# A change to a kernel

A Trainium2 kernel in Tile. Each change is traced through the code before it is run; then its result is given, and at the end why.

## The inputs

The reference program's inputs, by name, type and shape:

~~~text
L0_attn_x: float32 [1, 2048, 512]
L0_attn_w_qkv: float32 [512, 1536]
L0_attn_w_out: float32 [512, 512]
L0_attn_q_gain: float32 [16]
L0_ffn_gate_w: float32 [512, 8]
L0_ffn_w_gate: float32 [8, 512, 352]
L0_ffn_w_up: float32 [8, 512, 352]
L0_ffn_w_down: float32 [8, 352, 512]
L0_ffn_sw_gate: float32 [512, 704]
L0_ffn_sw_up: float32 [512, 704]
L0_ffn_sw_down: float32 [704, 512]
~~~

## The kernel

This version passes the check below. Parts that the changes do not touch are left out, as marked.

~~~python
from contextlib import ExitStack
import numpy as np
import concourse.bass as bass
import concourse.tile as tile
from concourse import mybir
from concourse.masks import make_causal_mask, make_identity
from concourse._compat import with_exitstack
F32 = mybir.dt.float32
AF = mybir.ActivationFunctionType
ALU = mybir.AluOpType
AX = mybir.AxisListType
PSUM = bass.MemoryType.PSUM
P = 128
S = 2048
DM = 512
NH = 16
HD = 32
NC = DM // P
QB = 512
NB = S // QB
NT = S // P
TPB = QB // P
NE = 8
HE = 352
EPS_QK = 1e-6
EPS_LN = 1e-5
MASKED = -1e30
GAIN_MAX = 40.0
def rope_table():
    half = HD // 2
    inv_freq = np.float32(10000.0) ** (-np.arange(half, dtype=np.float32) / np.float32(half))
    theta = np.arange(S, dtype=np.float32)[:, None] * inv_freq[None, :]
# ... lines 33 to 39 stand in the diff
        tc.tile_pool(name="fconst", bufs=1) as fc,
        tc.tile_pool(name="f1", bufs=1) as f1,
        tc.tile_pool(name="f2", bufs=2) as f2,
        tc.tile_pool(name="f3", bufs=3) as f3,
        tc.tile_pool(name="fps_av", bufs=1, space=PSUM) as ps_av,
        ExitStack() as bank_pools,
    ):
        ones = fc.tile([P, 32], F32, name="ones")
        nc.gpsimd.memset(ones, 1.0)
        KV, Q, PR = 7, 4, 3
# ... lines 50 to 53 left out
        k_at = [carve(QB, TPB) for _ in range(KV)]
        v_at = [carve(QB, TPB) for _ in range(KV)]
        q_at = [carve(QB, 1)[:, 0, :] for _ in range(Q)]
        qk_at = [carve(2 * QB, TPB) for _ in range(2)]
        pr_at = [carve(4 * QB, 4) for _ in range(PR)]
# ... lines 59 to 61 left out
        def banks(phase, pairs, single):
            bank_pools.close()
            pools.clear()
            for kind, bufs in (("s", pairs), ("m", single)):
                if bufs:
                    pool = tc.tile_pool(name=f"fps_{kind}{phase}", bufs=bufs, space=PSUM)
                    pools[kind] = bank_pools.enter_context(pool)
        def psum(name):
            return pools["m"].tile([P, QB], F32, tag="m", name=name)
        due = {}
        now = [0]
        def later(k, what):
            due.setdefault(now[0] + k, []).append(what)
        def x_transposed(t):
            def step():
                pst = psum(f"fps_xT{t}")
                for c in range(NC):
                    nc.tensor.transpose(pst[:, c * P : (c + 1) * P], xs[t][:, c * P : (c + 1) * P], ident)
                nc.scalar.copy(xT[:, t, :], pst)
            return [step]
        def qkv(u, tl):
            g, b = divmod(u, NB)
            t = b * TPB + tl
            ps = []
            def part(cs):
                if not ps:
                    ps.append(psum(f"fps_qkv{u}_{tl}")[:, 0 : 3 * P].rearrange("p (s m) -> p s m", s=3))
                for c in cs:
                    nc.tensor.matmul(
                        ps[0],
# ... lines 92 to 96 left out
            def first():
                part((0, 1))
            def second():
                part((2, 3))
                nc.scalar.copy(qk_at[u % 2][:, tl, :].rearrange("p (s m) -> p s m", s=2), ps[0][:, 0:2, :])
                nc.scalar.copy(v_at[u % KV][:, tl, :], ps[0][:, 2, :])
                if tl == TPB - 1:
                    norm_rope(u)
            return [first, second]
        def norm_rope(u):
# ... lines 107 to 122 left out
            def lengths():
                nc.vector.tensor_reduce(rn, sq.rearrange("p (h d) -> p h d", d=HD), AX.X, ALU.add)
            seed = []
            def roots():
                seed.append(inv_sqrt_seed(nc, small, rn, EPS_QK, f"frn{u}"))
            def scale():
# ... lines 129 to 132 left out
            def rotate(i):
# ... lines 134 to 138 left out
                else:
                    nc.gpsimd.tensor_tensor(t1, tmp[:, 0], tmp[:, 1], ALU.subtract)
                    nc.vector.tensor_tensor(t2, tmp[:, 2], tmp[:, 3], ALU.add)
            steps = (squares, lengths, roots, scale, lambda: rotate(0), lambda: rotate(1))
            for what, k in zip(steps, (0, 0, 1, 1, 2, 2) if u < NB else (1, 2, 2, 3, 4, 5)):
                later(k, what)
            for s in range(2):
                shorts.append((now[0] + (3 if u < EARLY else 4 if u < NB else 7), qk_transposed(u, s), u))
        ready = set()
        EARLY = 2
        def qk_transposed(u, s):
            def step():
                psr = psum(f"fps_qkT{u}_{s}")
                for tl in range(TPB):
                    nc.tensor.transpose(
                        psr[:, tl * P : (tl + 1) * P], qk_at[u % 2][:, tl, s * P : (s + 1) * P], ident
                    )
                dst = q_at[u % Q] if s == 0 else k_at[u % KV].rearrange("p t m -> p (t m)")
                if s == 0 and u < EARLY:
                    nc.vector.tensor_copy(dst, psr)
                else:
                    nc.scalar.copy(dst, psr)
                ready.add((u, s))
            return step
# ... lines 163 to 166 left out
        def project(t):
            ps = []
            def part(gs):
                if not ps:
                    ps.append(psum(f"fps_o{t}"))
                for g in gs:
                    nc.tensor.matmul(
                        ps[0], xs[t][:, g * P : (g + 1) * P], wo_sb[:, g, :], start=(g == 0), stop=(g == NC - 1)
                    )
            def first():
                part((0, 1))
            def second():
                part((2, 3))
                r = res.pop(t)
                nc.vector.tensor_tensor(r, ps[0], r, ALU.add)
                stats = small.tile([P, 6], F32, tag="ln_stats", name=f"fstats{t}")
                nc.vector.bn_stats(stats, r)
                mv = small.tile([P, 2], F32, tag="ln_mv", name=f"fmv{t}")
                nc.vector.bn_aggr(mv, stats)
                seed = []
                last = now[0] + 1 >= NU
                def normed():
                    rstd = small.tile([P, 1], F32, tag="ln_rstd", name=f"frstd{t}")
                    if last:
                        inv_sqrt(nc, small, rstd, mv[:, 1:2], EPS_LN, f"fln{t}")
                    else:
                        inv_sqrt_step(nc, small, rstd, mv[:, 1:2], EPS_LN, seed[0], f"fln{t}")
                    nc.vector.tensor_scalar(xs[t], r, mv[:, 0:1], rstd, ALU.subtract, ALU.mult)
                    nc.sync.dma_start(x1d[t * P : (t + 1) * P, :], xs[t])
                    shorts.append((now[0] + (1 if last else 3), gate_transposed(t), None))
# ... lines 197 to 200 left out
                else:
                    later(1, lambda: seed.append(inv_sqrt_seed(nc, small, mv[:, 1:2], EPS_LN, f"fln{t}")))
                    later(2, normed)
            return [first, second]
        def gate_transposed(t):
            def step():
                psx = psum(f"fps_x1T{t}")
                for c in range(NC):
                    nc.tensor.transpose(psx[:, c * P : (c + 1) * P], xs[t][:, c * P : (c + 1) * P], ident)
                x1T = x1T_at[t]
                nc.scalar.copy(x1T, psx)
                x1T_done(t, x1T)
                if t % TPB == TPB - 1:
                    shorts.insert(0, (now[0] + 1, gates(t // TPB), None))
            return step
        def gates(b):
            def back(by_e):
                def step():
                    pl = psum(f"fps_logits{b}")[:, 0:P]
                    nc.tensor.transpose(pl, by_e, ident)
# ... lines 221 to 223 left out
                return step
            def step():
                pg = psum(f"fps_gate{b}")[:, 0:P]
# ... lines 227 to 238 left out
            return step
# ... lines 240 to 249 left out
        def scores(n):
# ... lines 251 to 253 left out
            pss[n] = [pools["s"].tile([P, 2, QB], F32, tag="s", name=f"fps_s{n}_{j}") for j in range(2)]
# ... lines 255 to 263 left out
        def exps(n, j):
            off = offset(n)
            nc.scalar.activation(
                pr_at[n % PR][:, 2 * j : 2 * j + 2, off:], pss[n][j][:, :, off:], AF.Exp, bias=neg_gmax
# ... lines 268 to 276 left out
        def sums(n):
# ... lines 278 to 282 left out
            if kt == 1:
                accs[g, b] = f2.tile([P, 4, QB], F32, tag="acc", name=f"facc{g}_{b}")
            shares = ((nc.vector, slice(0, 3)), (nc.gpsimd, slice(3, 4)))
            for eng, hs in shares if kt < b * TPB else ((nc.vector, slice(0, 4)),):
                acc = first = accs[g, b][:, hs, :]
                if kt == 1:
                    first = pr_at[(n - 1) % PR][:, hs, :]
                    if off:
                        eng.tensor_copy(acc[:, :, 0:off], first[:, :, 0:off])
                eng.tensor_tensor(acc[:, :, off:], first[:, :, off:], pr[:, hs, off:], ALU.add)
        def values(n):
# ... lines 294 to 296 left out
            if kt == 0:
                avs[g, b] = ps_av.tile([P, QB], F32, tag="av", name=f"fps_av{g}_{b}")
# ... lines 299 to 306 left out
            if kt == TPB * b + TPB - 1:
                y = f2.tile([P, QB], F32, tag="y", name=f"fy{g}_{b}")
                nc.scalar.copy(y, avs.pop((g, b)))
                ends.append((now[0] + 1, normalize(g, b, y)))
        def normalize(g, b, y):
            def step():
                pm = psum(f"fps_sum{g}_{b}")
# ... lines 314 to 317 left out
                den = accs.pop((g, b))[:, 3, :]
                rec = f1.tile([P, QB], F32, tag="rec", name=f"frec{g}_{b}")
# ... lines 320 to 325 left out
                nc.scalar.activation(rec, rec, AF.Exp, scale=-1.0)
                later(1, lambda: refine(rec, den))
            def refine(rec, den):
                nc.vector.tensor_tensor(den, den, rec, ALU.mult)
                nc.vector.scalar_tensor_tensor(rec, den, -2.0, rec, ALU.add, ALU.mult)
# ... lines 331 to 341 left out
            return step
        x1T_at = [x1T_kept[:, t * DM : (t + 1) * DM] for t in range(NT // 2)]
# ... lines 344 to 352 left out
        def long_step(n):
            if not queue or not may_start(queue[0][0], n):
                return False
            for step in queue.pop(0)[1]:
                step()
            if not read and (not queue or queue[0][0] is None):
                read.append(n)
                x_is_read()
            return True
        def short_step(n):
            for i, (at, step, u) in enumerate(shorts):
                if at <= n and (u is None or u < Q or n > last_of[u - Q]):
                    del shorts[i]
                    step()
                    return True
            return False
        def end_step(n):
            if ends and ends[0][0] <= n:
                ends.pop(0)[1]()
        def values_before(n):
            while pending and pending[0] < n:
                values(pending.pop(0))
        with tc.manual_schedule():
            tiles = [(u, tl) for u in range(NB) for tl in range(TPB)]
            def tile_step(i):
                if i > 0 and i + 2 < NT:
                    x_transposed(i + 2)[0]()
                for step in qkv(*tiles[i]):
                    step()
                if i == 0:
                    x_transposed(1)[0]()
# ... lines 384 to 389 stand in the diff
                for what in due.pop(now[0], []):
                    what()
                for _ in range(2):
                    short_step(now[0])
            for u in range(NB, NC * NB):
                for tl in range(TPB):
                    queue.append((u, qkv(u, tl)))
            fillers = more_pieces(psum, [mem[:, i * QB : i * QB + W] for i in (31, 32)])
            n = 0
            while n < NU or pending or queue or shorts or ends or due:
# ... lines 400 to 402 left out
                elif n == NU:
                    banks(2, 0, 7)
                if n < NU:
                    g, b, kt = units[n]
                    if kt == 0:
                        assert {(g * NB + b, 0)} <= ready, (n, g, b)
                    if kt == b * TPB:
                        assert {(g * NB + b, 1)} <= ready, (n, g, b)
# ... lines 411 to 413 left out
                    pending.append(n)
# ... lines 415 to 418 left out
                if n < NT - EARLY * TPB:
# ... lines 420 to 422 left out
                    for what in due.pop(n, []):
                        what()
                    short_step(n)
                elif n < NU:
# ... lines 427 to 434 left out
                    elif not long_step(n):
                        values_before(n)
                    for what in due.pop(n, []):
                        what()
                else:
                    long_step(n)
                    long_step(n)
                    values_before(n)
                    end_step(n)
                    for what in due.pop(n, []):
                        what()
                    if n - NU in (0, 5, 6, 7):
                        fillers.pop(0)()
                    short_step(n)
                    short_step(n)
# ... lines 450 to 456 stand in the diff
I32 = mybir.dt.int32
BF16 = mybir.dt.bfloat16
GW = 2 * NC * HE
DW = 3 * DM
DOWNS = NE * GW
def load_first(nc, dst, g_src, u_src):
    n = NC * HE
    nc.sync.dma_start(dst[:, 0:n].rearrange("p (c h) -> p c h", c=NC), g_src.rearrange("(c p) h -> p c h", p=P))
    nc.sync.dma_start(dst[:, n : 2 * n].rearrange("p (c h) -> p c h", c=NC), u_src.rearrange("(c p) h -> p c h", p=P))
def load_down(nc, dst, d_src):
    full = HE // P
    d = dst.rearrange("p (c m) -> p c m", c=3)
    nc.sync.dma_start(d[:, 0:full, :], d_src[0 : full * P, :].rearrange("(c p) m -> p c m", p=P))
    nc.sync.dma_start(d[0 : HE - full * P, full, :], d_src[full * P : HE, :])
def inv_sqrt(nc, pool, dst, src, eps, name):
    n = src.shape[-1]
    y = pool.tile([P, n], F32, tag=f"is_y{n}", name=f"{name}_y")
    w = pool.tile([P, n], F32, tag=f"is_w{n}", name=f"{name}_w")
    nc.vector.tensor_scalar(src, src, eps, None, ALU.add)
    nc.vector.tensor_scalar(y.bitcast(I32), src.bitcast(I32), -0.5, float(0x5F3759DF), ALU.mult, ALU.add)
    for i in range(3):
        nc.vector.tensor_tensor(w, src, y, ALU.mult)
        nc.vector.scalar_tensor_tensor(w, w, -0.5, y, ALU.mult, ALU.mult)
        nc.vector.scalar_tensor_tensor(dst if i == 2 else y, w, 1.5, y, ALU.add, ALU.mult)
def inv_sqrt_seed(nc, pool, src, eps, name):
    n = src.shape[-1]
    y = pool.tile([P, n], F32, tag=f"is_y{n}", name=f"{name}_y")
    nc.scalar.activation(y, src, AF.Ln, bias=eps)
    nc.scalar.activation(y, y, AF.Exp, scale=-0.5)
    return y
def inv_sqrt_step(nc, pool, dst, src, eps, y, name):
    n = src.shape[-1]
    w = pool.tile([P, n], F32, tag=f"is_w{n}", name=f"{name}_w")
    nc.vector.scalar_tensor_tensor(w, src, eps, y, ALU.add, ALU.mult)
    nc.vector.scalar_tensor_tensor(w, w, -0.5, y, ALU.mult, ALU.mult)
    nc.vector.scalar_tensor_tensor(dst, w, 1.5, y, ALU.add, ALU.mult)
def shared_parts(shared):
    full = 2 * HE // P * P
    cut = lambda lo, n, c: shared[:, lo : lo + n].rearrange("p (c h) -> p c h", c=c)
    n = NC * full
    return cut(0, n, NC), cut(n, n, NC), cut(2 * n, NC * P, NC), cut(2 * n + NC * P, (full // P + 1) * DM, full // P + 1)
def load_shared_expert(nc, shared, sw_gate, sw_up, sw_down):
    wg, wu, wm, wd = shared_parts(shared)
# ... lines 500 to 509 left out
CH = (2 * HE + P - 1) // P
BT = 2
W = BT * P
def hidden(a):
    return a.rearrange("p (c m) -> p c m", c=CH)
def shared_up_piece(nc, shared, x, hid, j, psum, act):
    wg, wu, wm, _ = shared_parts(shared)
    x = x.rearrange("p (t c m) -> p t c m", t=BT, c=NC)
    def product(tag, w, lo):
        ps = psum(tag)
        for c in range(NC):
            nc.tensor.matmul(
                ps.rearrange("p (t m) -> p t m", t=BT),
# ... lines 523 to 526 left out
            )
        return ps
    if j < CH - 1:
        pg = product("g", wg, j * P)
        nc.scalar.activation(act, pg, AF.Silu)
        pu = product("u", wu, j * P)
        nc.vector.tensor_tensor(hid[:, j, :], pu, act, ALU.mult)
    else:
        half = P // 2
        pm = product("u", wm, 0)
# ... lines 537 to 543 stand in the diff
        for t in range(NT):
            pst = ps_gl.tile([P, DM], F32, tag="x", name=f"ps_glT{t}")
            for c in range(NC):
                nc.tensor.transpose(pst[:, c * P : (c + 1) * P], xs[t][:, c * P : (c + 1) * P], ident)
            x1T = x1T_place(t)
            nc.scalar.copy(x1T, pst)
            x1T_done(t, x1T)
            pg = ps_gl.tile([P, NE], F32, tag="g", name=f"ps_gl{t}")
            for c in range(NC):
                nc.tensor.matmul(pg, x1T[:, c * P : (c + 1) * P], gw[:, c, 0:NE], start=(c == 0), stop=(c == NC - 1))
            nc.vector.tensor_copy(logits[:, t, :], pg)
def sparse_moe(tc, big, shared, xs, ident, logits, w_gate, w_up, w_down, x1d, x1Td, x1T_kept, yd, accd, out):
# ... lines 556 to 558 left out
    with (
        tc.tile_pool(name="mconst", bufs=1) as mc,
        tc.tile_pool(name="m1", bufs=1) as m1,
        tc.tile_pool(name="m2", bufs=2) as m2,
        tc.tile_pool(name="m4", bufs=4) as m4,
        tc.tile_pool(name="m5", bufs=5) as m5,
        tc.tile_pool(name="ps_x", bufs=1, space=PSUM) as ps_x,
        tc.tile_pool(name="ps_gu", bufs=2, space=PSUM) as ps_gu,
        tc.tile_pool(name="ps_h", bufs=1, space=PSUM) as ps_h,
        tc.tile_pool(name="ps_d", bufs=2, space=PSUM) as ps_d,
    ):
        ones = mc.tile([P, P], F32, name="mones")
        nc.gpsimd.memset(ones, 1.0)
        taken = [DOWNS + (NE - 4) * DW]
        def lent(n):
            taken[0] += n
            return big[:, taken[0] - n : taken[0]]
        hid_lent = [hidden(lent(CH * W)) for _ in range(2)]
        lent_early = lent(2 * P)
        last_down = big[:, DOWNS + (NE - 1) * DW :]
        at_tile_size = 2 * NT * NTILES
        before = last_down[:, at_tile_size : at_tile_size + P]
        nc.gpsimd.affine_select(before, ones, [[1, P]], ALU.is_gt, 0.0, base=0, channel_multiplier=-1)
# ... lines 582 to 589 left out
        nc.gpsimd.iota(places_i, [[1, P]], base=0, channel_multiplier=0)
        places = lent_early[:, 0:P]
        nc.vector.tensor_copy(places, places_i)
        row_i = m1.tile([P, 1], I32, name="row_i")
        nc.gpsimd.iota(row_i, [[0, 1]], base=0, channel_multiplier=1)
        row = mc.tile([P, 1], F32, name="row_number")
        nc.vector.tensor_copy(row, row_i)
        tile_no = places[:, 0:NT]
        at_place = big[:, (NE - 1) * GW :][:, 0 : NT * P].bitcast(BF16).rearrange("p (k t m) -> p k t m", k=2, t=NT)
        at_tile = last_down[:, 0:at_tile_size].bitcast(BF16)
# ... lines 600 to 613 stand in the diff
        def wide(a):
            return a.unsqueeze(2).to_broadcast([P, NT, NE])
        def reduced(src, op, name):
            r = mc.tile([P, NT], F32, name=name)
            nc.vector.tensor_reduce(r, src, AX.X, op)
            return r
        nc.vector.tensor_tensor(sc, logits, wide(reduced(logits, ALU.max, "lmax")), ALU.subtract)
        nc.scalar.activation(sc, sc, AF.Exp)
        rsum = mc.tile([P, NT], F32, name="rsum")
        nc.vector.reciprocal(rsum, reduced(sc, ALU.add, "lsum"))
        nc.vector.tensor_tensor(sc, sc, wide(rsum), ALU.mult)
        blank = m5.tile([P, DM], F32, tag="row", name="blank")
# ... lines 626 to 629 left out
        for k in range(2):
# ... lines 631 to 634 left out
            nc.vector.tensor_tensor(hot, rank, wide(reduced(hot, ALU.max, f"first{k}")), ALU.is_equal)
            if k == 0:
                nc.vector.scalar_tensor_tensor(sc, hot, -4.0, sc, ALU.mult, ALU.add)
            hots.append(hot)
            tops.append(top)
# ... lines 640 to 642 left out
        nc.vector.tensor_tensor(both, by_e[0], by_e[1], ALU.add)
# ... lines 644 to 654 left out
        slot, start = (lent(2 * NT).rearrange("p (k t) -> p k t", k=2) for _ in range(2))
        def place():
# ... lines 657 to 659 left out
            nc.vector.tensor_tensor_scan(
                upto_flat, chain.rearrange("p e t -> p (e t)"), tot, 0.0, ALU.mult, ALU.add
            )
            up_i = m1.tile([P, NE], I32, name="up_i")
            nc.vector.tensor_scalar(up_i, upto[:, :, NT - 1], float(P - 1), None, ALU.add)
            pos = upto
            nc.vector.tensor_tensor(upto_flat, pc[:, 0, :], upto_flat, ALU.add)
            nc.vector.tensor_tensor(upto_flat, upto_flat, tot, ALU.subtract)
# ... lines 668 to 672 left out
            nc.vector.tensor_tensor_scan(ends, ones[:, 0:NE], whole, 0.0, ALU.mult, ALU.add)
            first = m1.tile([P, NE], F32, name="first_slot")
            nc.vector.tensor_tensor(first, ends, whole, ALU.subtract)
            nc.vector.tensor_tensor(pos, pos, first.unsqueeze(2).to_broadcast([P, NE, NT]), ALU.add)
# ... lines 677 to 679 left out
            for k in range(2):
                mine = chain
                nc.vector.tensor_tensor(mine, pos, by_e[k], ALU.mult)
                nc.vector.tensor_reduce(slot[:, k, :], mine.rearrange("p e t -> p t e"), AX.X, ALU.add)
# ... lines 684 to 687 left out
            nc.vector.tensor_tensor(slot, slot, start, ALU.subtract)
            past = m5.tile([P, DM], F32, tag="row", name="past")[:, 0 : NTILES * (NE - 1)]
# ... lines 690 to 697 left out
            nc.vector.tensor_reduce(expert, past, AX.X, ALU.add)
            for k, width in enumerate((GW, DW)):
# ... lines 700 to 716 left out
        def locate():
# ... lines 718 to 729 left out
            nc.vector.tensor_tensor(rows_of, pl[:, 0:NTILES], tiles_of, ALU.add)
        def load_routed(kind, e):
            if kind == "gu":
                load_first(nc, big[:, e * GW : (e + 1) * GW], w_gate[e], w_up[e])
            else:
                load_down(nc, big[:, DOWNS + e * DW : DOWNS + (e + 1) * DW], w_down[e])
        HALF = NT // 2
        NBL = NT // BT
        wd = shared_parts(shared)[3]
        hids, held = {}, {}
        def block_of_x(b):
            if b < NBL // 2:
                a = x1T_kept[:, b * BT * DM : (b + 1) * BT * DM]
            else:
                n = b - NBL // 2
                a = spare[:, 0 : BT * DM] if n == 0 else big[:, (n - 1) * BT * DM : n * BT * DM]
            return a
        def read_block(b):
            n = b - NBL // 2
# ... lines 749 to 755 stand in the diff
                return hid_lent[b % 2]
            return hidden(big[:, (3 * BT * DM + b % 2 * CH * W) :][:, 0 : CH * W])
        def shared_up(b, j):
            name = f"s{b}_{j}"
            def psum(tag):
                return ps_gu.tile([P, W], F32, tag=tag, name=f"ps_{tag}{name}")
            act = m2.tile([P, HE], F32, tag="h", name=f"act{name}")[:, 0:W]
            shared_up_piece(nc, shared, block_of_x(b), hid_of(b), j, psum, act)
        def shared_down(b, done):
            hid = hid_of(b)
            pds = [ps_d.tile([P, DM], F32, tag="d", name=f"ps_ds{b * BT + tl}") for tl in range(BT)]
            for tl, pd in enumerate(pds):
                for j in range(CH - 1):
                    nc.tensor.matmul(
                        pd, hid[:, j, tl * P : (tl + 1) * P], wd[:, j, :], start=(j == 0), stop=False
                    )
            for tl, pd in enumerate(pds):
                rows = slice(tl * P // 2, (tl + 1) * P // 2)
                nc.tensor.matmul(
                    pd, hid[rows, CH - 1, tl * P : (tl + 1) * P], wd[rows, CH - 1, :], start=False, stop=True
                )
            for tl, pd in enumerate(pds):
                done(b * BT + tl, pd)
        DIRECT = 2 * BT
        def row_of(t):
            if t < DIRECT:
                held[t] = xs[t]
            else:
                held[t] = m5.tile([P, DM], F32, tag="row", name=f"x1_{t}")
                nc.sync.dma_start(held[t], x1d[t * P : (t + 1) * P, :])
        def first_done(t, pd):
            x1 = held.pop(t)
            acc = m5.tile([P, DM], F32, tag="row", name=f"acc{t}") if t < DIRECT else x1
            nc.vector.tensor_tensor(acc, pd, x1, ALU.add)
            nc.sync.dma_start(accd[t * P : (t + 1) * P, :], acc)
# ... lines 791 to 793 left out
            r = m5.tile([P, DM], F32, tag="row", name=f"rows{i}")
# ... lines 795 to 797 left out
        def transposed(i):
            src = fetched.pop(i)
            pst = ps_x.tile([P, NC, P], F32, tag="x", name=f"ps_xT{i}")
            for c in range(NC):
                nc.tensor.transpose(pst[:, c, :], src[:, c * P : (c + 1) * P], ident)
            xT = m2.tile([P, NC, P], F32, tag="xT", name=f"xT{i}")
            nc.any.tensor_copy(xT, pst)
            return xT
        def hidden_transposed(i, h):
            ph = ps_h.tile([P, NHC, P], F32, tag="h", name=f"ps_hT{i}")
            for c, w in enumerate(widths):
                nc.tensor.transpose(ph[:w, c, :], h[:, c * P : c * P + w], ident)
            hT = m2.tile([P, NHC, P], F32, tag="hT", name=f"hT{i}")
# ... lines 811 to 813 left out
        def down(i, hT, at_d):
            pd = ps_d.tile([P, DM], F32, tag="d", name=f"ps_dr{i}")
            for c, w in enumerate(widths):
                nc.tensor.matmul(
                    pd,
                    hT[:w, c, :],
                    big[:w, bass.ds(at_d + (DOWNS + c * DM), DM)],
                    start=(c == 0),
                    stop=(c == NHC - 1),
                )
# ... lines 824 to 842 stand in the diff
        def early_rows(t):
            with_experts(t, held[t])
# ... lines 845 to 855 stand in the diff
            downs = lambda *es: [("d", e) for e in es]
            loads = {
                (1, 0): gus(0, 1, 2),
                (1, 1): gus(4, 5),
                (1, 2): gus(6, 3),
                (2, 0): downs(0, 3, 5),
                (2, 4): gus(7) + downs(6, 7),
                (3, 0): downs(1, 4),
                (3, 5): downs(2),
            }
            for tl in range(BT):
# ... lines 867 to 873 stand in the diff
                            row_of(b * BT + tl)
                    for load in loads.get((b, j), ()):
                        load_routed(*load)
                    if (b, j) == (1, 3):
                        count()
                        place()
                    if (b, j) in ((1, 4), (2, 0)):
                        place_choice(b - 1)
                    if (b, j) == (2, 3):
# ... lines 883 to 886 left out
            shared_down(NBL // 2 - 1, first_done)
            read_block(NBL // 2)
            def routed(todo, first_xT):
                prev, xT = None, first_xT
                for i in todo:
                    if i + 3 in todo:
                        fetch(i + 3)
                    at_e, at_d = (
                        nc.tensor.value_load(table[0:1, k, i : i + 1], min_val=0, max_val=(NE - 1) * width)
                        for k, width in enumerate((GW, DW))
                    )
                    for kind, at in (("g", 0), ("u", NC * HE)):
                        ps = ps_gu.tile([P, HE], F32, tag=kind, name=f"ps_{kind}r{i}")
                        for c in range(NC):
                            nc.tensor.matmul(
                                ps,
                                xT[:, c, :],
                                big[:, bass.ds(at_e + (at + c * HE), HE)],
# ... lines 905 to 907 left out
                        if kind == "g":
                            h = m2.tile([P, HE], F32, tag="h", name=f"h{i}")
                            nc.scalar.activation(h, ps, AF.Silu)
# ... lines 911 to 914 left out
                        else:
                            nc.vector.tensor_tensor(h, ps, h, ALU.mult)
# ... lines 917 to 920 left out
                return prev
            prev = routed(range(USUAL), xT)
            shared_up(NBL // 2, 0)
            hT = hidden_transposed(prev[0], prev[1])
            down(prev[0], hT, prev[2])
        needed = nc.values_load(more, min_val=0, max_val=1, skip_runtime_bounds_check_because="it is a comparison")
        with tc.If(needed > 0), in_order():
            for i in range(USUAL, NTILES):
                fetch(i)
# ... lines 930 to 941 stand in the diff
                        shared_up(b, j)
# ... lines 943 to 954 stand in the diff
        tc.tile_pool(name="aconst2", bufs=1) as ac,
        tc.tile_pool(name="pp", bufs=6) as pp,
        tc.tile_pool(name="ps_s", bufs=5, space=PSUM) as ps_s,
        tc.tile_pool(name="ps_av", bufs=1, space=PSUM) as ps_av,
        tc.tile_pool(name="ps_m", bufs=2, space=PSUM) as ps_m,
    ):
        mask = ac.tile([P, P], F32, name="mask")
        make_causal_mask(nc, mask, MASKED)
        kT, vn = ([
# ... lines 964 to 970 left out
        def qkv(t):
            b, tl = divmod(t, TPB)
            pst = ps_m.tile([P, QB], F32, tag="m", name=f"ps_xT{t}")
            for c in range(NC):
                nc.tensor.transpose(pst[:, c * P : (c + 1) * P], xs[t][:, c * P : (c + 1) * P], ident)
# ... lines 976 to 978 left out
            for s in range(3):
                psq = ps_m.tile([P, QB], F32, tag="m", name=f"ps_qkv{t}_{s}")
# ... lines 981 to 988 left out
                dst = qk[:, s * DM : (s + 1) * DM] if s < 2 else vn[b][:, tl, :]
                nc.scalar.copy(dst, psq)
# ... lines 991 to 993 left out
            nc.vector.tensor_reduce(rn, sq.rearrange("p (h d) -> p h d", d=HD), AX.X, ALU.add)
            nc.gpsimd.tensor_scalar(rn, rn, EPS_QK, None, ALU.add)
            nc.gpsimd.tensor_tensor(rn, rn, pow_mh, ALU.pow)
# ... lines 997 to 1011 left out
            nc.gpsimd.tensor_tensor(t1, tmp[:, 0], tmp[:, 1], ALU.subtract)
            nc.gpsimd.tensor_tensor(t2, tmp[:, 2], tmp[:, 3], ALU.add)
            qks[t] = qk
        def qk_transposed(t):
            b, tl = divmod(t, TPB)
            qk = qks.pop(t)
            qTs[t] = turn(6 * DM, 3, t, DM).rearrange("p (c m) -> p c m", c=NC)
            for s, dst in ((0, qTs[t]), (1, kT[b][:, :, tl * P : (tl + 1) * P])):
                psr = ps_m.tile([P, NC, P], F32, tag="m", name=f"ps_qkT{t}_{s}")
                for g in range(NC):
                    at = s * DM + g * P
                    nc.tensor.transpose(psr[:, g, :], qk[:, at : at + P], ident)
                nc.vector.tensor_copy(dst, psr)
        sums, yT, avs = {}, {}, {}
        def probabilities(t, g, i):
            b, tl = divmod(t, TPB)
            r = slice(32 * i, 32 * i + 32)
            if i == 0:
                sums[t, g] = small.tile([P, 4, NB], F32, tag="sums", name=f"sums{t}_{g}")
            mx = small.tile([P, NB], F32, tag="mx", name=f"mx{t}_{g}_{i}")
            st = []
            for j in range(b + 1):
                w = QB if j < b else (tl + 1) * P
                ps = ps_s.tile([P, QB], F32, tag="s", name=f"ps_s{t}_{g}_{i}_{j}")
                nc.tensor.matmul(
                    ps[:, :w], qTs[t][r, g, :], kT[j][r, g, :w], start=True, stop=(j < b)
                )
                if j == b:
                    nc.tensor.matmul(ps[:, w - P : w], ident, mask, start=False, stop=True)
                nc.vector.tensor_reduce(
                    mx[:, j : j + 1], ps[:, :w], AX.X, ALU.max, negate=(b == 0)
                )
                st.append((ps, w))
            negmax = mx[:, 0:1]
            if b > 0:
                nm = small.tile([P, 1], F32, tag="nm", name=f"nm{t}_{g}_{i}")
# ... lines 1048 to 1050 left out
            for j, (ps, w) in enumerate(st):
                e = pp.tile([P, QB], F32, tag="p", name=f"p{t}_{g}_{i}_{j}")
                nc.scalar.activation(
                    e[:, :w], ps[:, :w], AF.Exp, bias=negmax, accum_out=sums[t, g][:, i, j : j + 1]
                )
                pr.append((e, w))
            return t, g, i, pr
        def values(t, g, i, pr):
            b, tl = divmod(t, TPB)
            h = 4 * g + i
            if i == 0:
                avs[t, g] = ps_av.tile([P, P], F32, tag="av", name=f"ps_av{t}_{g}")
            av = avs[t, g]
            for j, (e, w) in enumerate(pr):
                pm = ps_m.tile([P, QB], F32, tag="m", name=f"ps_pT{t}_{g}_{i}_{j}")
                for at in range(0, w, P):
                    nc.tensor.transpose(pm[:, at : at + P], e[:, at : at + P], ident)
                pT = pp.tile([P, QB], F32, tag="pT", name=f"pT{t}_{g}_{i}_{j}")
# ... lines 1069 to 1081 left out
            sm = sums.pop((t, g))
            rec = small.tile([P, 4], F32, tag="rec", name=f"rec{t}_{g}")
            if b > 0:
                nc.vector.tensor_reduce(rec, sm[:, :, : b + 1], AX.X, ALU.add)
# ... lines 1086 to 1088 left out
            wide = small.tile([P, 4, HD], F32, tag="wide", name=f"wide{t}_{g}")
            nc.gpsimd.tensor_copy(wide, rec.unsqueeze(2).to_broadcast([P, 4, HD]))
            pm = ps_m.tile([P, QB], F32, tag="m", name=f"ps_rec{t}_{g}")
            nc.tensor.transpose(pm[:, 0:P], wide.rearrange("p h d -> p (h d)"), ident)
            recT = small.tile([P, P], F32, tag="recT", name=f"recT{t}_{g}")
            nc.any.tensor_copy(recT, pm[:, 0:P])
            nc.vector.tensor_tensor(yT[t][:, g, :], avs.pop((t, g)), recT, ALU.mult)
        def project(t):
            y = yT.pop(t)
# ... lines 1098 to 1100 left out
            nc.vector.tensor_tensor(xs[t], po, xs[t], ALU.add)
            layer_norm(xs[t], xs[t])
# ... lines 1103 to 1137 left out
    sw_down: bass.AP,
    rope: bass.AP,
    out: bass.AP,
):
    nc = tc.nc
    const = ctx.enter_context(tc.tile_pool(name="const", bufs=1))
    small = ctx.enter_context(tc.tile_pool(name="small", bufs=4))
    nc.scalar.preload_act_table_set("natural_log_exp_and_others")
    ident = const.tile([P, P], F32, name="ident")
# ... lines 1147 to 1152 stand in the diff
    taken = [NE * EW]
    def carve(n):
        taken[0] -= n
        return big[:, taken[0] : taken[0] + n]
    xa = carve(NT * DM).rearrange("p (t m) -> p t m", t=NT)
    xs = [xa[:, t, :] for t in range(NT)]
    dram = ctx.enter_context(tc.tile_pool(name="dram", bufs=1, space=bass.MemoryType.DRAM))
    x1d = dram.tile([S, DM], F32, name="x1d")
    x1Td = dram.tile([P, NT // 2 * DM], F32, name="x1Td")
    yd = dram.tile([NTILES * P, DM], F32, name="yd")
    accd = dram.tile([S // 2, DM], F32, name="accd")
    x1T_kept = big[:, DOWNS : DOWNS + NT // 2 * DM]
    def x1T_done(t, a):
        n = t - NT // 2
        if n >= 0:
            nc.sync.dma_start(x1Td[:, n * DM : (n + 1) * DM], a)
    def layer_norm(dst, src):
        stats = small.tile([P, 6], F32, tag="ln_stats", name="ln_stats")
        nc.vector.bn_stats(stats, src)
        mv = small.tile([P, 2], F32, tag="ln_mv", name="ln_mv")
        nc.vector.bn_aggr(mv, stats)
        rstd = small.tile([P, 1], F32, tag="ln_rstd", name="ln_rstd")
# ... lines 1175 to 1187 stand in the diff
        gain = ac.tile([P, NH], F32, name="gain")
        nc.sync.dma_start(gain, q_gain.partition_broadcast(P))
        wq_sb = [carve(3 * DM) for _ in range(NC)]
        def load_x(b):
            for t in range(b * TPB, (b + 1) * TPB):
                nc.sync.dma_start(xs[t], x[0, t * P : (t + 1) * P, :])
        def load_w(g, queues=(nc.sync,)):
            cols = slice(g * P, (g + 1) * P)
            for c in range(NC):
# ... lines 1197 to 1216 left out
        mem = big[:, 0 : taken[0]]
# ... lines 1218 to 1220 left out
        nc.vector.tensor_reduce(neg_gmax, gabs, AX.X, ALU.max, negate=True)
        small_gain = ac.tile([P, 1], F32, name="small_gain")
        nc.vector.tensor_scalar(small_gain, neg_gmax, -GAIN_MAX, None, ALU.is_ge)
        choice = ac.tile([P, 1], mybir.dt.int32, name="choice")
        nc.vector.tensor_copy(choice, small_gain)
        bounded = nc.values_load(
            choice[0:1, 0:1], min_val=0, max_val=1, skip_runtime_bounds_check_because="it is a comparison"
        )
        with tc.If(bounded > 0) as branch:
# ... lines 1230 to 1236 stand in the diff
            load_shared()
            def x1T_place(t):
                n = t if t < NT // 2 else t % 4
# ... lines 1240 to 1246 stand in the diff
                    piece()
    sparse_moe(tc, big, shared, xs, ident, logits, w_gate, w_up, w_down, x1d, x1Td, x1T_kept, yd, accd, out)
_INS = [
    "L0_attn_x",
    "L0_attn_w_qkv",
    "L0_attn_w_out",
    "L0_attn_q_gain",
    "L0_ffn_gate_w",
    "L0_ffn_w_gate",
# ... lines 1256 to 1262 left out
def kernel(**inputs):
# ... lines 1264 to 1272 left out
    for name, a in given.items():
        arrays[f"in_{name}_dram"] = a
        args.append(
            nc.dram_tensor(f"in_{name}_dram", a.shape, _mybir.dt.from_np(a.dtype), kind="ExternalInput").ap()
        )
    for i, (shape, dtype) in enumerate(_OUTS):
        dt = _mybir.dt.from_np(_np.dtype(dtype))
        args.append(nc.dram_tensor(f"out_{i}_dram", shape, dt, kind="ExternalOutput").ap())
# ... lines 1281 to 1285 left out
~~~

## The check

Each version is built for the chip and then run in the instruction-level simulator with its race detector on. The run must end, and the outputs must be finite and agree with the reference within bounds. A version can fail by a data race, a semaphore race, a deadlock, NaN or inf, wrong values, a read of memory that it has not written, or a refusal by the build. The simulator fills memory that was never written with NaN and refuses most reads of bytes that still belong to an earlier tile. Tile gives a tile its slot at its first write; tiles of one tag take their slots in the order in which the code first writes them, while other ready work may be reordered; a deadlock over slots is found when the kernel is built. The race detector takes semaphore waits and drains, with what follows from them, as order. Queue order serves between TensorE's matmuls and transposes, except in the row-tile case below; on another engine it does not order a compute instruction's write after an earlier compute instruction's read, whatever the distance. It also counts as data races, when nothing orders them, two engines on one PSUM bank and 32-partition quadrant, reads included; two matmuls from different row tiles of one tiling mode into one bank and quadrant; and two Pool instructions in which different Q7 cores both read or both write the same 16 partitions, the cores being counted from each operand's start partition. A wait on an engine's compute instruction covers its earlier compute instructions. Most reads of SBUF or PSUM bytes last written under another tensor's name are refused, padding included.

## Change 1, to the kernel above

~~~diff
--- before.py
+++ after.py
@@ -33,7 +33,7 @@
     return np.concatenate([np.cos(theta), np.sin(theta)], axis=1).astype(np.float32)
 def fast_attention(
     tc, mem, xT, xa, x, x1d, wq_sb, wo_sb, gain, rope_sb, gw, logits, ident, neg_gmax, small, x_is_read,
-    x1T_kept, x1T_done, more_pieces,
+    x1T_kept, x1T_done, more_pieces, keep_busy,
 ):
     nc = tc.nc
     with (
@@ -384,6 +384,7 @@
                     x_transposed(2)[0]()
             banks(0, 2, 3)
             x_transposed(0)[0]()
+            keep_busy(psum("fps_busy"), 6)
             for i in range(EARLY * TPB):
                 now[0] = i - EARLY * TPB
                 tile_step(i)
@@ -450,7 +451,8 @@
                     if n - NU in (1, 2):
                         fillers.pop(0)()
                 n += 1
-            assert not fillers
+            while fillers:
+                fillers.pop(0)()
 EW = 2 * NC * HE + 3 * DM
 NTILES = (2 * S + NE * (P - 1)) // P
 USUAL = 2 * S // P + NE // 2
@@ -537,7 +539,7 @@
         nc.scalar.activation(act[half:, :], pm[:half, :], AF.Silu)
         nc.vector.tensor_tensor(hid[0:half, j, 0:P], pm[half:, 0:P], act[half:, 0:P], ALU.mult)
         nc.vector.tensor_tensor(hid[half:, j, P:], pm[half:, P:], act[half:, P:], ALU.mult)
-HID0 = 5 * GW
+HIDS = 5 * GW, DOWNS + 5 * DW
 def gate_logits(tc, xs, gw, logits, ident, x1T_place, x1T_done):
     nc = tc.nc
     with tc.tile_pool(name="ps_gl", bufs=2, space=PSUM) as ps_gl:
@@ -600,14 +602,6 @@
         at_tile = at_tile.rearrange("p (k t d i) -> p k t d i", k=2, t=NT, d=2)
         rows_of = mc.tile([P, NTILES], I32, name="rows_of")
         spare = m1.tile([P, CH * W], F32, name="spare")
-        def layer_norm(dst, src, name):
-            stats = m2.tile([P, 6], F32, tag="ln_stats", name=f"stats{name}")
-            nc.vector.bn_stats(stats, src)
-            mv = m2.tile([P, 2], F32, tag="ln_mv", name=f"mv{name}")
-            nc.vector.bn_aggr(mv, stats)
-            rstd = m2.tile([P, 1], F32, tag="ln_rstd", name=f"rstd{name}")
-            inv_sqrt(nc, m2, rstd, mv[:, 1:2], EPS_LN, f"ln{name}")
-            nc.vector.tensor_scalar(dst, src, mv[:, 0:1], rstd, ALU.subtract, ALU.mult)
         def by_expert(name):
             return lent(NT * NE).rearrange("p (t e) -> p t e", t=NT)
         sc = by_expert("sc")
@@ -749,7 +743,7 @@
             nc.sync.dma_start(block_of_x(b), x1Td[:, n * BT * DM : (n + 1) * BT * DM])
         def hid_of(b):
             if b == 0:
-                return hidden(big[:, HID0 : HID0 + CH * W])
+                return hidden(big[:, HIDS[0] : HIDS[0] + CH * W])
             if b == NBL // 2 - 1:
                 return hidden(spare[:, :])
             if b < NBL // 2:
@@ -824,19 +818,37 @@
             y = m4.tile([P, DM], F32, tag="y", name=f"y{i}")
             nc.any.tensor_copy(y, pd)
             nc.sync.dma_start(yd[i * P : (i + 1) * P, :], y)
-        def with_experts(t, acc):
+        brought = {}
+        def bring(t):
             for k in range(2):
                 y = m4.tile([P, DM], F32, tag="y", name=f"y{k}_{t}")
                 nc.gpsimd.indirect_dma_start(
                     y, None, yd, bass.IndirectOffsetOnAxis(ap=slot_i[:, k, t : t + 1], axis=0)
                 )
+                brought[t, k] = y
+        def with_experts(t, acc):
+            for k in range(2):
+                y = brought.pop((t, k))
                 nc.vector.scalar_tensor_tensor(acc, y, tops[k][:, t : t + 1], acc, ALU.mult, ALU.add)
-        def finish(t, acc):
-            layer_norm(acc, acc, t)
+        norm_at = big[:, 3 * GW : 3 * GW + 5 * NT].rearrange("p (i t) -> p i t", i=5)
+        norms = lambda i, t, n=1: norm_at[:, i, t : t + n]
+        scalings = []
+        def statistics(t, acc):
+            stats = m2.tile([P, 6], F32, tag="ln_stats", name=f"stats{t}")
+            nc.vector.bn_stats(stats, acc)
+            nc.vector.bn_aggr(norm_at[:, 0:2, t], stats)
+        def roots(t, n):
+            nc.gpsimd.tensor_scalar(norms(2, t, n), norms(1, t, n), EPS_LN, None, ALU.add)
+            nc.gpsimd.tensor_tensor(norms(2, t, n), norms(2, t, n), norms(4, t, n), ALU.pow)
+            nc.gpsimd.tensor_tensor(norms(3, t, n), norms(0, t, n), norms(2, t, n), ALU.mult)
+            nc.gpsimd.tensor_scalar(norms(3, t, n), norms(3, t, n), -1.0, None, ALU.mult)
+        def scaled(t, acc):
+            nc.scalar.activation(acc, acc, AF.Identity, bias=norms(3, t), scale=norms(2, t))
             nc.sync.dma_start(out[0, t * P : (t + 1) * P, :], acc)
         def read_rows(b):
             for t in range(b * BT, (b + 1) * BT):
                 row_of(t)
+        def read_old(b):
             for t in range(b * BT - HALF, (b + 1) * BT - HALF):
                 held[t] = m5.tile([P, DM], F32, tag="row", name=f"old{t}")
                 nc.sync.dma_start(held[t], accd[t * P : (t + 1) * P, :])
@@ -845,11 +857,29 @@
         def old_rows(t):
             acc = held.pop(t)
             with_experts(t, acc)
-            finish(t, acc)
+            statistics(t, acc)
+            roots(t, 1)
+            scalings.append((step[0] + 1, lambda: scaled(t, acc)))
         def second_done(t, pd):
             acc = held.pop(t)
             nc.vector.tensor_tensor(acc, pd, acc, ALU.add)
-            finish(t, acc)
+            statistics(t, acc)
+            if t % BT == BT - 1:
+                roots(t - 1, 2)
+            scalings.append((step[0] + 1, lambda: scaled(t, acc)))
+        def last_done(t, pd):
+            acc = held.pop(t)
+            nc.vector.tensor_tensor(acc, pd, acc, ALU.add)
+            statistics(t, acc)
+            scalings.append(acc)
+            if t < NT - 1:
+                return
+            roots(t - 1, 2)
+            one, two = scalings
+            nc.scalar.activation(one, one, AF.Identity, bias=norms(3, t - 1), scale=norms(2, t - 1))
+            nc.scalar.dma_start(out[0, (t - 1) * P : t * P, :], one)
+            nc.vector.tensor_scalar(two, two, norms(0, t), norms(2, t), ALU.subtract, ALU.mult)
+            nc.sync.dma_start(out[0, t * P : (t + 1) * P, :], two)
         in_order = lambda: tc.manual_schedule(engines={mybir.EngineType.PE, mybir.EngineType.SP})
         with in_order():
             gus = lambda *es: [("gu", e) for e in es]
@@ -867,7 +897,8 @@
                 row_of(tl)
             for b in range(1, NBL // 2):
                 for j in range(CH):
-                    shared_up(b, j)
+                    if (b, j) != (1, 0):
+                        shared_up(b, j)
                     if j == 0:
                         shared_down(b - 1, first_done)
                         for tl in range(BT):
@@ -930,12 +961,15 @@
             last = routed(range(USUAL, NTILES), transposed(USUAL))
             hT = hidden_transposed(last[0], last[1])
             down(last[0], hT, last[2])
-        with in_order():
+        ET = mybir.EngineType
+        step = [0]
+        with tc.manual_schedule(engines={ET.PE, ET.SP, ET.DVE, ET.Pool, ET.Activation}):
+            nc.gpsimd.memset(norm_at[:, 4, :], -0.5)
             work = {}
             for b in range(NBL // 2, NBL):
                 first = b * BT
-                work[b] = [lambda t=first + k: early_rows(t) for k in range(BT)]
-                work[b] += [lambda t=first - HALF + k: old_rows(t) for k in range(BT)]
+                work[b] = [(old_rows, first - HALF + k) for k in range(BT)]
+                work[b] += [(early_rows, first + k) for k in range(BT)]
             for b in range(NBL // 2, NBL):
                 for j in range(CH):
                     if (b, j) != (NBL // 2, 0):
@@ -943,12 +977,22 @@
                     if j == 0:
                         if b > NBL // 2:
                             shared_down(b - 1, second_done)
-                        read_rows(b)
+                        read_old(b)
                         if b + 1 < NBL:
                             read_block(b + 1)
-                    elif work[b]:
-                        work[b].pop(0)()
-            shared_down(NBL - 1, second_done)
+                    while scalings and scalings[0][0] <= step[0]:
+                        scalings.pop(0)[1]()
+                    if j == 1:
+                        read_rows(b)
+                    if j >= 2:
+                        add, t = work[b][j - 2]
+                        add(t)
+                    if j < len(work[b]):
+                        bring(work[b][j][1])
+                    step[0] += 1
+            while scalings:
+                scalings.pop(0)[1]()
+            shared_down(NBL - 1, last_done)
 def general_attention(tc, mem, more, x1d, xs, wq_sb, wo_sb, gain, rope_sb, ident, pow_mh, layer_norm, small):
     nc = tc.nc
     with (
@@ -1147,6 +1191,11 @@
     make_identity(nc, ident)
     pow_mh = const.tile([P, 32], F32, name="pow_mh")
     nc.gpsimd.memset(pow_mh, -0.5)
+    def keep_busy(ps, n):
+        for _ in range(n):
+            nc.tensor.matmul(ps[:, 0:P], ident, ident, start=True, stop=True)
+    with tc.tile_pool(name="ps_busy", bufs=1, space=PSUM) as ps_busy:
+        keep_busy(ps_busy.tile([P, P], F32, name="busy"), 16)
     big = const.tile([P, NE * EW], F32, name="big")
     shared = const.tile([P, 2 * EW], F32, name="shared")
     logits = const.tile([P, NT, NE], F32, name="logits")
@@ -1175,13 +1224,14 @@
         nc.gpsimd.tensor_scalar(rstd, mv[:, 1:2], EPS_LN, None, ALU.add)
         nc.gpsimd.tensor_tensor(rstd, rstd, pow_mh[:, 0:1], ALU.pow)
         nc.vector.tensor_scalar(dst, src, mv[:, 0:1], rstd, ALU.subtract, ALU.mult)
-    def first_block(psum, acts):
-        def piece(j):
+    def first_pieces(psum, acts):
+        def piece(b, j):
             return lambda: shared_up_piece(
-                nc, shared, x1T_kept[:, 0 : BT * DM], hidden(big[:, HID0 : HID0 + CH * W]), j,
-                lambda tag: psum(f"ps_{tag}s0_{j}")[:, 0:W], acts[j % 2],
+                nc, shared, x1T_kept[:, b * BT * DM : (b + 1) * BT * DM],
+                hidden(big[:, HIDS[b] : HIDS[b] + CH * W]), j,
+                lambda tag: psum(f"ps_{tag}s{b}_{j}")[:, 0:W], acts[j % 2],
             )
-        return [piece(j) for j in range(CH)]
+        return [piece(0, j) for j in range(CH)] + [piece(1, 0)]
     def load_shared():
         load_shared_expert(nc, shared, sw_gate, sw_up, sw_down)
     with tc.tile_pool(name="aconst", bufs=1) as ac, tc.tile_pool(name="asmall", bufs=3) as asmall:
@@ -1230,7 +1280,7 @@
             xT = shared[:, 0 : NT * DM].rearrange("p (t m) -> p t m", t=NT)
             fast_attention(
                 tc, mem, xT, xa, x, x1d, wq_sb, wo_sb, gain, rope_sb, gw, logits, ident, neg_gmax, asmall, load_shared,
-                x1T_kept, x1T_done, first_block,
+                x1T_kept, x1T_done, first_pieces, keep_busy,
             )
         with branch.Else():
             general_attention(tc, mem, shared, x1d, xs, wq_sb, wo_sb, gain, rope_sb, ident, pow_mh, layer_norm, asmall)
@@ -1240,7 +1290,7 @@
                 return (x1T_kept if t < NT // 2 else mem)[:, n * DM : (n + 1) * DM]
             gate_logits(tc, xs, gw, logits, ident, x1T_place, x1T_done)
             with tc.tile_pool(name="ps_first", bufs=4, space=PSUM) as ps_first:
-                for piece in first_block(
+                for piece in first_pieces(
                     lambda name: ps_first.tile([P, QB], F32, tag="f", name=name),
                     [mem[:, i * QB : i * QB + W] for i in (31, 32)],
                 ):
~~~

### Trace

1. The diff, in order.
- `fast_attention` gains `keep_busy`. One "m" PSUM tile, `fps_busy`, takes 6 matmuls after `x_transposed(0)`.
- `while fillers` replaces the assert; there are now 7 fillers.
- `HIDS` adds `DOWNS + 5 * DW` for block 1.
- The MoE `layer_norm` and its `ln_mv`, `ln_rstd` tiles go.
- `with_experts` splits into `bring` (tag "y", 4 slots) and the add.
- `norm_at` is `big[:, 3*GW : 3*GW+80]`; `statistics`, `roots`, `scaled`, `last_done` are new.
- `read_rows` splits in two (tag "row", 5 slots).
- `shared_up(1, 0)` is skipped in the MoE.
- The tail is ordered by hand on five engines, with a new step order.
- 16 matmuls run in a `ps_busy` pool at the start. `first_pieces` makes the 7 pieces for both attention branches.

2. `keep_busy`: `nc.tensor.matmul(ps[:, 0:P], ident, ident, start=True, stop=True)`. The operands are SBUF fp32, the output 128 columns, within one bank. `make_identity(nc, ident)` writes `ident` earlier, so the matmul is given a wait. Each matmul starts its own group, so no old bits count. In `banks(0, 2, 3)` the banks are 1 + 4 + 3 = 8, unchanged. `fps_busy` takes an "m" slot with no reader, so its release follows its last matmul, and later tiles do not wait on a missing read. `ps_busy` closes before the attention pools open.

3. Does block 1's piece write where block 1 is later read? CH = 831 // 128 = 6 and W = 256, so CH * W = 1536 = DW. `taken` starts at DOWNS + 4*DW, so `hid_lent[0]` is DOWNS+4*DW to +5*DW and `hid_lent[1]` is DOWNS+5*DW to +6*DW. `hid_of(1)` gives `hid_lent[b % 2]`, which is `hid_lent[1]` and equals HIDS[1]. Both are views of `big`, so the name also agrees.

4. Are those columns live when written? DOWNS = 8 * 2816 = 22528, so HIDS[1] is 30208 to 31744. `xa` is 26624 to 34816, so xs[7] begins at exactly 30208; piece (1,0) writes `hid[:, 0, :]`, 30208 to 30464, the first half of xs[7]. The loop pops fillers at n-NU = 0, 1, 2, 5, 6, 7, six in all; the seventh is popped after the loop has emptied `queue`, `shorts`, `ends` and `due`. So `gate_transposed(7)` and the store of xs[7] to `x1d` are earlier in the code, and the vector write must wait for both. Later, `row_of` uses xs only for t < 4; row 7 is loaded from `x1d`. In the other branch the pieces follow `gate_logits`. The overlap closes.

5. What of the piece's inputs? x is `x1T_kept[:, 1024:2048]`, rows 2 and 3, written by `gate_transposed`. `acts[0]` is at 15872 to 16128, beyond HIDS[0]'s end at 15616. Two "m" tiles out of 7 suffice. In the MoE, `lent_early` begins at DOWNS+6*DW, beyond the hidden values, and the load of down 5 at (2,0) is written after `shared_down(1)`. Lines 582 to 589 are left out; no printed line writes the range between. Skipping (1,0) leaves chunks 1 to 5 to the MoE, and both attention branches supply chunk 0.

6. `norm_at` is at 8448 to 8528. The tail's x blocks use 0 to 3072 and its hidden values 3072 to 6144, so these are disjoint. Earlier holders are expert 3's gate weights, read by `routed`, under the `If` as well; those reads precede the memset in the code, which therefore waits. Row 4 is set to -0.5 on all 16 columns before `roots` reads it. Rows 0 and 1 come from `bn_aggr(norm_at[:, 0:2, t], stats)`, shape [P, 2] with step 16, then rows 2 and 3 from Pool. All operands are SBUF, and the Pool `pow` form is the one already used with `pow_mh`.

7. Are the values right? Row 2 is (var + eps)^-0.5, row 3 is -mean * rstd, and `scaled` computes acc * rstd - mean * rstd. The Trainium skill's ScalarE page allows per-partition scale and bias operands and lists identity among the cheap functions present in every set. `last_done` uses the subtract-multiply form for row 15 and the affine form for row 14. For t odd, `roots(t - 1, 2)` covers both rows before any scaling runs. The lambdas hold the t and acc of their own call.

8. Does the "y" tag block? j=0 brings old0 (2 tiles), j=1 old1 (4 in all). At j=2 `add(t)` consumes old0, then early0 is brought; j=3 consumes old1 and brings early1; j=4 and 5 consume the rest. Each release precedes the next claim in program order, so four slots suffice. Work indexes j-2 = 0..3 match four entries.

9. Does the "row" tag block? Take b=5. At j=0 rows 8 and 9 are live; `read_old` adds 2, making 4. Rows 0 and 1 of b=4 were scaled at its j=3 and j=4. At j=1 the scalings of 8 and 9 come due (step + 1) and run before `read_rows`, with their stores ahead on SP; then one free slot and two released ones serve two new rows. For b=4 nothing is held but rows 0 and 1. For b=7 the old rows scale at j=3 and j=4, so only 14 and 15 remain live.

10. Could five fixed queues form a cycle? ACT's scaling waits on Pool `roots`, which at j=0 stands before `bring`; `roots` waits on DVE statistics, which wait on gathers issued earlier on Pool. SP stores wait on ACT instructions written earlier, row 15's on a DVE one. Every wait seen points backward in the code, including PSUM "g", "u" and "d" tiles, whose readers are written before the next claim. No cycle forms.

11. Does the `scalings` list mix types? `while scalings` drains the tuples before `shared_down(NBL - 1, last_done)`; then two accs are appended and `one, two = scalings` unpacks exactly two. `step` is assigned before any call of the functions that read it. The two last stores go to different rows of `out`.

12. Were waits lost with the old `layer_norm`? Its `ln_mv` and `ln_rstd` tiles went with it; the new dependencies run through views of `big` and through `ln_stats`, tracked as accesses. Gathers still follow the writes of `yd` in the code.

13. No fault stands. The riskiest access is the seventh filler's write into xs[7]'s columns, closed by its place after the emptied loop and by `DIRECT = 2 * BT`, which limits later xs reads to rows 0 to 3. Next is the hand-ordered tail, closed by the slot counts. The remaining doubt is the left-out lines and the strided `bn_aggr` output. The forecast is a pass.

Verdict before the run: it passes the check (chance of passing: 80 in 100).

### Result

The version passed the check. It also gave the right result on a Trainium2 chip.

## Why change 1 passed

A near version deadlocked:

~~~text
DeadlockException: Deadlock detected!
Tile old2_19704 (needed by I-19705, InstDMACopy from kernel.py::853) is waiting for a slot of tag 'row' of pool 'm5' (bufs=5); all of that tag's slots are held by old1_19541, x1_10_19700, x1_11_19702, x1_8_19535, x1_9_19537.
If the tiles on a line above must be live at the same time, raise bufs= for their tag or give some of them another tag.
  line 1328, in kernel: with _tile.TileContext(nc) as tc:
~~~

From that version to this one:

~~~diff
--- before.py
+++ after.py
@@ -849,4 +849,5 @@
             for t in range(b * BT, (b + 1) * BT):
                 row_of(t)
+        def read_old(b):
             for t in range(b * BT - HALF, (b + 1) * BT - HALF):
                 held[t] = m5.tile([P, DM], F32, tag="row", name=f"old{t}")
@@ -968,6 +969,6 @@
             for b in range(NBL // 2, NBL):
                 first = b * BT
-                work[b] = [(early_rows, first + k) for k in range(BT)]
-                work[b] += [(old_rows, first - HALF + k) for k in range(BT)]
+                work[b] = [(old_rows, first - HALF + k) for k in range(BT)]
+                work[b] += [(early_rows, first + k) for k in range(BT)]
             for b in range(NBL // 2, NBL):
                 for j in range(CH):
@@ -977,9 +978,11 @@
                         if b > NBL // 2:
                             shared_down(b - 1, second_done)
-                        read_rows(b)
+                        read_old(b)
                         if b + 1 < NBL:
                             read_block(b + 1)
                     while scalings and scalings[0][0] <= step[0]:
                         scalings.pop(0)[1]()
+                    if j == 1:
+                        read_rows(b)
                     if j >= 2:
                         add, t = work[b][j - 2]
~~~

The likeliest place to break was the five-slot tag `row` in the hand-ordered tail. At b = 5, j = 0, x1_8 and x1_9 are live: `second_done` has just added them, and their scalings fall due one step later. `read_old(b)` makes four live. At j = 1 the `while scalings` loop releases both before `if j == 1:` / `read_rows(b)` claims x1_10 and x1_11. Old rows go first in `work[b]`, so old0 and old1 of b = 4 were scaled at its j = 3 and j = 4.

The near version read new and old rows together at j = 0, ahead of that loop, and put old rows last. old1 was then added at j = 5 of b = 4 and due at j = 0 of b = 5, after the reads. Live were old1, x1_8, x1_9, x1_10 and x1_11, exactly the five holders in the message, with old2 waiting. Every store that frees a holder or lets one go stands behind old2's load on the ordered SP queue, so the wait closes on itself; the message names the holders, and this queue cycle comes from the code. The rule: in one engine's fixed order, a slot's release must precede the claim that needs it.

The trace in hindsight. The pass was reached for sound reasons. Step 9 decided it: four rows live at j = 0 of b = 5, two released at j = 1 before two claims; recounted, it holds. Step 10 gave the matching queue argument. Step 13 ranked the seventh filler first; the near version's deadlock shows the row slots to be the tighter place. Step 5 rested partly on a left-out block (lines 582 to 589). The result settles the doubts of step 13 about the left-out lines and the strided `bn_aggr` output for this check, and the chip run gave the right result as well.

To carry over. When a hand-ordered loop postpones the stores that free a tag's slots, list the live tiles at each claim and check that each needed release stands earlier in the order than the claim.
